# A change to a kernel

A Trainium2 kernel in raw Bass. Each change is traced through the code before it is run; then its result is given, and at the end why.

## The inputs

The reference program's inputs, by name, type and shape:

~~~text
L0_attn_x: float32 [2, 512, 256]
L0_attn_Wq: float32 [256, 256]
L0_attn_bq: float32 [256]
L0_attn_Wk: float32 [64, 256]
L0_attn_bk: float32 [64]
L0_attn_Wv: float32 [64, 256]
L0_attn_bv: float32 [64]
L0_attn_Wo: float32 [256, 256]
L0_attn_bo: float32 [256]
L0_ffn_w_gate: float32 [256, 8]
L0_ffn_w1: float32 [8, 256, 1024]
L0_ffn_w2: float32 [8, 1024, 256]
L0_c: float32 [2, 256]
L0_wmod: float32 [256, 1536]
~~~

## The kernel

This version passes the check below. Parts that the changes do not touch are left out, as marked.

~~~python
from contextlib import ExitStack
import concourse.bass as bass
from concourse import mybir
F32 = mybir.dt.float32
BF16 = mybir.dt.bfloat16
I32 = mybir.dt.int32
ALU = mybir.AluOpType
ACT = mybir.ActivationFunctionType
AX_X = mybir.AxisListType.X
P = 128
def adaln_attention_moe_kernel(nc, x, c_t, wmod, wkqv_t, bkq, bv, wo_t, bo, w_gate, w1, w2,
                               rope_cos, rope_sin, rope_rot, out):
    B = c_t.shape[1]
    S, D = x.shape
    T = S // B
    HD = 8
    HQ = D // HD
    HKV = bv.shape[0] // HD
    G = HQ // HKV
    NG = B * HKV
    E, _, F = w1.shape
    CAP = S // E
    DC = D // P
    NT = S // P
    TB = T // P
# ... lines 26 to 30 left out
    TAGS = 4
# ... lines 32 to 38 left out
    assert (P, T, TB, G, DC, CAP, NG % SLOTS) == (128, 512, 4, 4, 2, P, 0)
    mod_dram = nc.dram_tensor("mod_scratch", (4, B, D), F32, kind="Internal").ap()
    qx_dram = nc.dram_tensor("qx_scratch", (B * HQ, HD * COMBOS, T), BF16, kind="Internal").ap()
    kx_dram = nc.dram_tensor("kx_scratch", (NG, HD * COMBOS, T), BF16, kind="Internal").ap()
    routed_dram = nc.dram_tensor("routed_scratch", (E * CAP, D + TAGS), F32, kind="Internal").ap()
    x1_dram = nc.dram_tensor("x1_scratch", (S, D), F32, kind="Internal").ap()
    with ExitStack() as ctx:
        def sb(name, shape, dt):
            return ctx.enter_context(nc.sbuf_tensor("sb_" + name, shape, dt))
        def sem(name):
            return ctx.enter_context(nc.semaphore(name))
        bank = [ctx.enter_context(nc.psum_tensor(f"bank{i}", [P, 512], F32)) for i in range(8)]
        max_bank, exp_bank, o_bank, tr_bank = bank[0:4], bank[4:6], bank[6], bank[7]
        B_TILES = -(-(HKV + HQ) * HD // P)
        TILE_ROWS = [min(P, (HKV + HQ) * HD - n * P) for n in range(B_TILES)] * B
        Q_ROW = HKV * HD
        PROJ_BANK = [4, 5, 3, 6, 4, 5]
        ROT_BANK = [7, 2, 0, 7, 6, 4]
        ROWS_BANK = [1, 7]
        V_BANK = [6, 5]
        X_BANK = [0, 1, 4, 5]
        CHUNK = DC * F
        wbuf = sb("experts", [P, 2 * E * CHUNK], F32)
        pbuf = sb("probs", [P, 2 * G * T], F32)
        qx = sb("qx", [P, SLOTS, G, T], BF16)
        kx = sb("kx", [P, SLOTS, T], BF16)
        xres = sb("x", [P, NT, D], F32)
# ... lines 66 to 68 left out
        rows = sb("mod_rows", [P, 4, B, D], F32)
        osb = sb("o_sbuf", [P, T], F32)
# ... lines 71 to 73 left out
        wg_sb = sb("w_gate", [P, DC, E], F32)
# ... lines 75 to 77 left out
        ident = sb("ident", [P, P], F32)
        ident_h = sb("ident_h", [P, P], BF16)
        before = sb("before", [P, P], BF16)
# ... lines 81 to 86 left out
        stats = sb("stats", [P, NT, 6], F32)
        meanvar = sb("meanvar", [P, NT, 2], F32)
        rstd = sb("rstd", [P, NT], F32)
        minus_half = sb("minus_half", [P, NT], F32)
        negmax = sb("negmax", [P, 2, G * TB], F32)
        negparts = sb("negparts", [P, 2, G * TB], BF16)
        shift_rows = sb("shift_rows", [2 * G * TB, 2, P], BF16)
        rden = sb("rden", [P, TB, G], F32)
        expert_no = sb("expert_no", [P, NT, E], F32)
        g_work = sb("g_work", [P, 2, NT, E], F32)
        g_one = sb("g_one", [P, 8, NT], F32)
        onehot = sb("onehot", [P, NT, E], BF16)
        gate_e, is_top = g_work[:, 0], g_work[:, 1]
        one = sb("one", [P, 1], F32)
# ... lines 101 to 106 stand in the diff
            at[0] += words
            assert at[0] <= 2 * E * CHUNK
            return wbuf[:, at[0] - words:at[0]]
        wmod_sb = early(DC * CH * D).rearrange("p (c n) -> p c n", c=DC)
        NKQV = (HQ + 2 * HKV) * HD
        wkqv_sb = early(DC * NKQV).rearrange("p (c n) -> p c n", c=DC)
        at[0] = 8 * CHUNK
        b0_words = [[early(T) for _ in range(3)] for _ in range(3)]
        b0_parts = [early(PARTS * T // 2).bitcast(BF16).rearrange("p (a t) -> p a t", a=PARTS)
                    for _ in range(3)]
        assert at[0] >= 9 * CHUNK
# ... lines 118 to 126 stand in the diff
        HALF = S * D // P
        h2_at = 2 * (E - 1) * CHUNK + HALF // B
        h2x = wbuf[:, h2_at:h2_at + NT * (D + TAGS)].rearrange("p (t d) -> p t d", t=NT)
# ... lines 130 to 135 stand in the diff
        gain, share = (kx[:].rearrange("p a b -> p (a b)").bitcast(F32)[:, k * D:(k + 1) * D] for k in range(2))
        x1_slots = vx[:].rearrange("p g c -> p (g c)")[:, 0:2 * D].rearrange("p (a d) -> p a d", a=2)
# ... lines 138 to 143 stand in the diff
        w2_sb = [wbuf[:, (2 * e + 1) * CHUNK:(2 * e + 2) * CHUNK].rearrange("p (t d) -> p t d", t=FT)
                 for e in range(E)]
        w1_v = w1.rearrange("e (c p) f -> e p c f", p=P)
        w2_v = w2.rearrange("e (t p) d -> e p t d", p=P)
        x_v = x.rearrange("(t p) d -> p t d", p=P)
        out_v = out.rearrange("(t p) d -> p t d", p=P)
        def q_rows(b, lo, hi):
            return qx_dram[b * HQ + lo:b * HQ + hi].rearrange("h (d r a) t -> (h d) r (a t)", r=PARTS, a=PARTS)
        def k_rows(b):
            return kx_dram[b * HKV:(b + 1) * HKV].rearrange("h (d a r) t -> (h d) a r t", r=PARTS, a=PARTS)
        def copies(ap):
            return ap.unsqueeze(1).to_broadcast([ap.shape[0], PARTS, ap.shape[1]])
        def q_parts(b, lo, hi):
            row = Q_ROW + lo * HD
            tile, row = B_TILES * b + row // P, row % P
            return copies(tile_parts[tile].rearrange("p a t -> p (a t)")[row:row + (hi - lo) * HD])
        Q_ENDS = [((n + 1) * P - Q_ROW) // HD for n in range(B_TILES - 1)] + [HQ]
        c_in, wmod_in, wmod_rest_in, wkqv_in, bias_in, rope_in, wo_in = map(
            sem, ("c_in", "wmod_in", "wmod_rest_in", "wkqv_in", "bias_in", "rope_in", "wo_in"))
        x_in = [sem(f"x_in{b}") for b in range(B)]
        consts = sem("consts")
        ident_done, masks_done, rows_clear = sem("ident_done"), sem("masks_done"), sem("rows_clear")
        routed_zero, zeros_done, o_clear = map(
            sem, ("routed_zero", "zeros_done", "o_clear"))
        c_exp_done, silu_done, mod_done, mod_saved = map(
            sem, ("c_exp_done", "silu_done", "mod_done", "mod_saved"))
        stats_done = sem("stats_done")
        var_done, rstd_done, xn_done = map(sem, ("var_done", "rstd_done", "xn_done"))
        xT_done, hT_by_dve, hT_by_act = map(sem, ("xT_done", "hT_by_dve", "hT_by_act"))
        proj_done, v_proj_done, biased, rotated = map(
            sem, ("proj_done", "v_proj_done", "biased", "rotated"))
        rot_read, rot_copied, vx_done = map(sem, ("rot_read", "rot_copied", "vx_done"))
# ... lines 176 to 182 left out
        mod_written, rows_in = sem("mod_written"), sem("rows_in")
# ... lines 184 to 187 left out
        a_done, max_done, b_done, exp_done, pv_done = map(
            sem, ("a_done", "max_done", "b_done", "exp_done", "pv_done"))
        neg_hi, neg_done, negT_done, shift_saved = map(
            sem, ("neg_hi", "neg_done", "negT_done", "shift_saved"))
        vs_done, o_saved, oT_done, rden_done, norm_done = map(
            sem, ("vs_done", "o_saved", "oT_done", "rden_done", "norm_done"))
        h2_norm, rT_saved, gate_tagged = map(
            sem, ("h2_norm", "rT_saved", "gate_tagged"))
        w_in = [sem(f"w_in{k}") for k in range(2)]
        aT_done, aT_by_dve, aT_by_act, wo_done = map(
            sem, ("aT_done", "aT_by_dve", "aT_by_act", "wo_done"))
        var2_done, rstd2_done, h2_done, h2T_done, h2T_by_dve, h2T_by_act = map(
            sem, ("var2_done", "rstd2_done", "h2_done", "h2T_done", "h2T_by_dve", "h2T_by_act"))
        logits_done, gate_sub, gate_exp, onehot_done, count_done = map(
            sem, ("logits_done", "gate_sub", "gate_exp", "onehot_done", "count_done"))
        slots_done, scattered, rT_done = map(sem, ("slots_done", "scattered", "rT_done"))
        routed_in = [sem(f"routed_in{k}") for k in range(E)]
# ... lines 205 to 211 stand in the diff
        x1_in = [sem(f"x1_in{k}") for k in range(2)]
        y_out = [sem(f"y_out{k}") for k in range(2)]
        block = ctx.enter_context(nc.Block())
        TURNS = (NG - 4) // SLOTS
        @block.sync
        def _(sp):
            sp.dma_start(cT[:], c_t.rearrange("(c p) b -> p c b", p=P)).then_inc(c_in, 16)
            sp.dma_start(xres[:, 0:TB, :], x_v[:, 0:TB, :]).then_inc(x_in[0], 16)
            wmod_v = wmod.rearrange("(c p) n -> p c n", p=P)
            sp.dma_start(wmod_sb[:, :, 0:2 * D], wmod_v[:, :, 0:2 * D]).then_inc(wmod_in, 16)
            sp.dma_start(wkqv_sb, wkqv_t.rearrange("(c p) n -> p c n", p=P)).then_inc(wkqv_in, 16)
# ... lines 223 to 229 stand in the diff
            sp.dma_start(wmod_sb[:, :, 2 * D:], wmod_v[:, :, 2 * D:]).then_inc(wmod_rest_in, 16)
            sp.dma_start(bv_sb[:], bv.rearrange("(a n) -> a n", a=1).to_broadcast([P, HKV * HD])).then_inc(vo_bias_in, 16)
            sp.dma_start(bo_sb[:], bo.rearrange("(a n) -> a n", a=1).to_broadcast([P, D])).then_inc(vo_bias_in, 16)
            sp.dma_start(wo_sb[:], wo_t.rearrange("(c p) n -> p c n", p=P)).then_inc(wo_in, 16)
            sp.dma_start(wg_sb[:], w_gate.rearrange("(c p) n -> p c n", p=P)).then_inc(wo_in, 16)
            sp.wait_ge(consts, 2)
            sp.wait_ge(rows_clear, 1)
            for a in range(PARTS):
                sp.wait_ge(split_by_dve, a + 1)
# ... lines 239 to 261 left out
            def period(it, v, load=True, shift=True, expert=True):
# ... lines 263 to 272 left out
                if v % 2:
                    sp.dma_start(wbuf[:, bass.ds(g * CHUNK, CHUNK)].rearrange("p (c f) -> p c f", c=DC),
                                 w1_v[2 * it + (1 + v) // 2]).then_inc(w_in[0], 16)
                else:
                    sp.dma_start(wbuf[:, bass.ds(g * CHUNK, CHUNK)].rearrange("p (t d) -> p t d", t=FT),
                                 w2_v[2 * it + v // 2]).then_inc(w_in[1], 16)
            period(-1, 3)
            sp.wait_ge(rows_copied, 3)
            sp.dma_start(mod_dram.rearrange("m b d -> b m d"),
                         mod_pair.rearrange("b (m d) -> b m d", m=4)).then_inc(mod_written, 16)
            sp.wait_ge(mod_written, 16)
# ... lines 284 to 289 stand in the diff
            period(TURNS, 0, load=False)
            period(TURNS, 1, load=False, expert=False)
            x1_v = x1_dram.rearrange("(t p) d -> p t d", p=P)
            for b in range(B):
                ts = slice(b * TB, (b + 1) * TB)
                sp.wait_ge(x1_done, TB // 2 * (b + 1))
                sp.dma_start(x1_v[:, ts, :], xres[:, ts, :]).then_inc(x1_written, 16)
                sp.dma_start(out_v[:, ts, :], xres[:, ts, :]).then_inc(x1_out, 16)
            sp.wait_ge(scattered, 16 * NT)
            for e in range(E):
                sp.dma_start(routed[:, e, :], routed_dram[e * CAP:(e + 1) * CAP, :]).then_inc(routed_in[e], 16)
            sp.dma_start(w1_sb[E - 1], w1_v[E - 1]).then_inc(w7_in, 16)
            sp.dma_start(w2_sb[E - 1], w2_v[E - 1]).then_inc(w7_in, 16)
            sp.wait_ge(x1_out, 16 * B)
        @block.gpsimd
        def _(pool):
            step = [0]
            def link(ins):
                step[0] += 1
                ins.then_inc(pool_step, 1)
                pool.wait_ge(pool_step, step[0])
            link(nc.gpsimd.memset(ident[:], 0.0))
            nc.gpsimd.affine_select(out=ident[:], in_=ident[:], compare_op=ALU.not_equal, fill=1.0,
                                    base=0, pattern=[[-1, P]], channel_multiplier=1).then_inc(ident_done, 1)
# ... lines 314 to 317 left out
            for b in range(B):
                ts = slice(b * TB, (b + 1) * TB)
                pool.wait_ge(var_done, b + 1)
                nc.gpsimd.tensor_tensor(rstd[:, ts], rstd[:, ts], minus_half[:, ts],
                                        ALU.pow).then_inc(rstd_done, 1)
                pool.wait_ge(rstd_done, b + 1)
            pool.wait_ge(ident_done, 1)
            link(nc.gpsimd.tensor_copy(ident_h[:], ident[:]))
            link(nc.gpsimd.memset(ones_h[:], 1.0))
            nc.gpsimd.affine_select(out=before[:], in_=ones_h[:], compare_op=ALU.is_gt, fill=0.0,
                                    base=0, pattern=[[1, P]], channel_multiplier=-1).then_inc(masks_done, 1)
            pool.wait_ge(masks_done, 1)
# ... lines 330 to 335 stand in the diff
                biased_w, turned_w, sum_w = (w[0:r, :] for w in tile_words[n])
                part = tile_parts[n]
                pool.wait_ge(rot_copied, n - 1)
                link(nc.gpsimd.tensor_tensor(turned_w, turned_w, sin_sb[0:r, :], ALU.mult))
                link(nc.gpsimd.tensor_tensor(sum_w, biased_w, cos_sb[0:r, :], ALU.mult))
                link(nc.gpsimd.tensor_tensor(sum_w, sum_w, turned_w, ALU.add))
                link(nc.gpsimd.tensor_copy(part[0:r, 0, :], sum_w))
                link(nc.gpsimd.tensor_tensor(sum_w, sum_w, part[0:r, 0, :], ALU.subtract))
                link(nc.gpsimd.tensor_copy(part[0:r, 1, :], sum_w))
# ... lines 345 to 356 left out
            pool.wait_ge(rows_in, 16)
            pool.wait_ge(vo_bias_in, 32)
            sign = ga_bo[:].rearrange("p b d -> p (b d)")
            for m in (0, 3):
                gate = rows[:, m].rearrange("p b d -> p (b d)")
                link(nc.gpsimd.tensor_scalar(sign, gate, 0.0, 2.0, ALU.is_ge, ALU.mult))
                link(nc.gpsimd.tensor_scalar(sign, sign, -1.0, None, ALU.add))
# ... lines 364 to 367 left out
            for b in range(B):
                nc.gpsimd.tensor_tensor(wo_ga[:, b], wo_sb[:], rows[:, 0, b].unsqueeze(1).to_broadcast([P, DC, D]),
                                        ALU.mult).then_inc(wo_scaled, 1)
                pool.wait_ge(wo_scaled, b + 1)
            for b in range(B):
                link(nc.gpsimd.tensor_tensor(ga_bo[:, b], rows[:, 0, b], bo_sb[:], ALU.mult))
                for t in range(b * TB, (b + 1) * TB):
                    nc.gpsimd.tensor_tensor(xres[:, t], xres[:, t], ga_bo[:, b], ALU.add).then_inc(xg_done, 1)
# ... lines 376 to 379 left out
            nc.gpsimd.iota(h2x[:, :, D:D + 1], pattern=[[-P, NT], [0, 1]], base=FAR, channel_multiplier=-1,
                           allow_small_or_imprecise_dtypes=True).then_inc(tags_done, 1)
            pool.wait_ge(tags_done, 1)
            pool.dma_start(routed_dram.rearrange("(p e) d -> p e d", p=P),
                           zeros_row[:].unsqueeze(1).to_broadcast([P, E, D + TAGS])).then_inc(routed_zero, 16)
            for b in range(B):
                ts = slice(b * TB, (b + 1) * TB)
                pool.wait_ge(var2_done, b + 1)
                nc.gpsimd.tensor_tensor(rstd[:, ts], rstd[:, ts], minus_half[:, ts],
                                        ALU.pow).then_inc(rstd2_done, 1)
                pool.wait_ge(rstd2_done, b + 1)
            pool.wait_ge(routed_zero, 16)
            for b in range(B):
                pool.wait_ge(h2_done, b + 1)
                pool.wait_ge(slots_done, b + 1)
                for t in range(b * TB, (b + 1) * TB):
# ... lines 396 to 401 stand in the diff
            pool.wait_ge(x1_written, 16 * B)
            def gather(e):
                pool.wait_ge(token_done, e + 1)
                if e >= 2:
                    pool.wait_ge(y_scaled, e - 1)
                pool.indirect_dma_start(
                    x1_slots[:, e % 2, :], None, x1_dram[:, :],
                    bass.IndirectOffsetOnAxis(ap=token_of[:, e:e + 1], axis=0),
                    bounds_check=S - 1, oob_is_err=False).then_inc(x1_in[e % 2], 16)
# ... lines 411 to 413 left out
            for e in range(E):
# ... lines 415 to 418 left out
                if e + 2 < E:
                    gather(e + 2)
            for k in range(2):
                pool.wait_ge(y_out[k], 16 * (E // 2))
        @block.scalar
        def _(act):
            act.wait_ge(c_in, 16)
            nc.scalar.activation(c_exp[:], cT[:], ACT.Exp, scale=-1.0).then_inc(c_exp_done, 1)
            def modulate(b, c):
                act.wait_ge(mod_saved, 2)
                act.wait_ge(xT_done, 2 * b + c + 1)
                nc.scalar.activation(hT[:, c, b * T:(b + 1) * T], bank[X_BANK[2 * b + c]][:], ACT.Identity,
                                     bias=mod_shift[:, c, b:b + 1],
                                     scale=mod_scale[:, c, b:b + 1]).then_inc(hT_by_act, 1)
            def add_bias(n):
# ... lines 434 to 437 left out
                nc.scalar.activation(tile_words[n][0][0:r, :], bank[PROJ_BANK[n]][0:r, :], ACT.Identity,
                                     bias=bkq_sb[0:r, n % B_TILES:n % B_TILES + 1]).then_inc(biased, 1)
            def copy_rotated(n):
                r = TILE_ROWS[n]
                act.wait_ge(rotated, n + 1)
                nc.scalar.copy(tile_words[n][1][0:r, :], bank[ROT_BANK[n]][0:r, :]).then_inc(rot_copied, 1)
            def copy_rows(half):
                act.wait_ge(rows_done, half + 1)
                src = bank[ROWS_BANK[half]][0:B, :]
                dst = mod_pair[:, half * 2 * D:(half + 1) * 2 * D]
                if half == 0:
                    nc.scalar.copy(dst, src).then_inc(rows_copied, 1)
                else:
                    nc.scalar.activation(dst[:, 0:D], src[:, 0:D], ACT.Identity,
                                         bias=one[0:B]).then_inc(rows_copied, 1)
                    nc.scalar.copy(dst[:, D:], src[:, D:]).then_inc(rows_copied, 1)
# ... lines 454 to 478 left out
            def save_o(steps):
                act.wait_ge(pv_done, steps)
                nc.scalar.copy(osb[:], o_bank[:]).then_inc(o_saved, 1)
            period(-1, 3)
            with act.Fori(0, TURNS) as it:
                for v in range(SLOTS):
                    period(it, v)
            for v in range(3):
                period(TURNS, v)
            save_o(4 * NG)
            def gate_exps(b):
                act.wait_ge(gate_sub, b + 1)
                e_b = gate_e[:, b * TB:(b + 1) * TB]
                nc.scalar.activation(e_b, e_b, ACT.Exp).then_inc(gate_exp, 1)
# ... lines 493 to 503 stand in the diff
                    if e >= 2 and k == 0:
                        act.wait_ge(y_done, e - 1)
                    nc.scalar.activation(
                        gelu[:, e % 2, k * FT // 2:(k + 1) * FT // 2, :].rearrange("p f s -> p (f s)"),
                        bank[2 * (e % 2) + k][:], ACT.Gelu_apprx_tanh).then_inc(gelu_done, 1)
        @block.vector
        def _(dve):
            step = [0]
            def link(ins):
# ... lines 513 to 527 left out
            def norm_stats(b, done, round, taken=0):
# ... lines 529 to 533 left out
                ts = slice(b * TB, (b + 1) * TB)
                nc.vector.tensor_scalar(rstd[:, ts], meanvar[:, ts, 1], EPS, None, ALU.add).then_inc(done, 1)
# ... lines 536 to 544 left out
            mod_ps = bank[7][:, 0:2 * DC * B].rearrange("p (m c b) -> p m c b", m=2, c=DC)
# ... lines 546 to 549 left out
            nc.vector.tensor_scalar(hT[:, 0, 0:T], bank[X_BANK[0]][:], mod_scale[:, 0, 0:1], mod_shift[:, 0, 0:1],
                                    ALU.mult, ALU.add).then_inc(hT_by_dve, 1)
            dve.wait_ge(x_in[1], 16)
            norm_stats(1, var_done, 0)
            def rope_split(n):
# ... lines 555 to 558 left out
                link(nc.vector.tensor_tensor(sum_w, biased_w, cos_sb[0:r, :], ALU.mult))
                dve.wait_ge(rotated, n + 1)
                rotated_ps = nc.vector.tensor_tensor(turned_w, bank[ROT_BANK[n]][0:r, :], sin_sb[0:r, :], ALU.mult)
                rotated_ps.then_inc(rot_read, 1)
                dve.wait_ge(rot_read, n + 1)
                link(nc.vector.tensor_tensor(sum_w, sum_w, turned_w, ALU.add))
# ... lines 565 to 571 left out
            def save_v(b):
# ... lines 573 to 575 left out
                for k in range(TB):
                    nc.vector.tensor_tensor(
                        dst[:, :, k, :],
                        bank[V_BANK[b]][:, k * HKV * HD:(k + 1) * HKV * HD].rearrange("p (h d) -> p h d", h=HKV),
                        bv_sb[:].rearrange("p (h d) -> p h d", h=HKV), ALU.add).then_inc(vx_done, 1)
            dve.wait_ge(rope_in, 48)
# ... lines 582 to 585 left out
            def take_max(count, buf, col, i):
                dve.wait_ge(a_done, count)
                nc.vector.tensor_reduce(negmax[:, buf, col:col + 1], max_bank[i][:], AX_X, ALU.max,
# ... lines 589 to 605 left out
            def norm(g, it, u):
# ... lines 607 to 610 left out
                nc.vector.tensor_tensor(
                    attn[:, it, :, u * G * HD:(u + 1) * G * HD].rearrange("p q (i d) -> p q i d", i=G),
                    o[:, :, :, 0:HD], rden[:].unsqueeze(3).to_broadcast([P, TB, G, HD]),
# ... lines 614 to 651 left out
            def residual(k, from_bank):
                b = 2 * k // TB
                dve.wait_ge(wo_done, k + 1)
                if k == 0:
                    dve.wait_ge(xg_done, NT)
                y = bank[from_bank][:].rearrange("p (t d) -> p t d", t=2)
                ts = slice(2 * k, 2 * k + 2)
                nc.vector.tensor_tensor(xres[:, ts, :], xres[:, ts, :], y, ALU.add).then_inc(x1_done, 1)
                dve.wait_ge(x1_done, k + 1)
            def modulate_rows(b):
                ts = slice(b * TB, (b + 1) * TB)
                dve.wait_ge(h2T_done, DC * (b + 1))
                link(nc.vector.tensor_tensor(h2[:, ts], h2[:, ts],
                                             rows[:, 2, b].unsqueeze(1).to_broadcast([P, TB, D]), ALU.mult))
                nc.vector.tensor_tensor(h2[:, ts], h2[:, ts],
                                        rows[:, 1, b].unsqueeze(1).to_broadcast([P, TB, D]),
                                        ALU.add).then_inc(h2_done, 1)
            def over_e(ap):
                return ap.unsqueeze(2).to_broadcast([P, TB, E])
            def of_batch(b):
                ts = slice(b * TB, (b + 1) * TB)
                return [gate_e[:, ts], is_top[:, ts]] + [g_one[:, k, ts] for k in range(7)]
            def start_gates(b):
                gates, tops, top = of_batch(b)[0:3]
                logits = bank[2][:, 0:TB * E].rearrange("p (t e) -> p t e", e=E)
# ... lines 677 to 679 left out
            def choose(b):
                gates, tops, top, total, best, place, number, over, gate = of_batch(b)
                dve.wait_ge(gate_exp, b + 1)
                nc.vector.tensor_reduce(total, gates, AX_X, ALU.add).then_inc(exps_taken, 1)
# ... lines 684 to 688 left out
                link(nc.vector.tensor_tensor(tops, gates, over_e(gate), ALU.is_equal))
                link(nc.vector.tensor_tensor(tops, tops, expert_no[:, b * TB:(b + 1) * TB], ALU.mult))
                link(nc.vector.tensor_reduce(best, tops, AX_X, ALU.max))
                nc.vector.tensor_tensor(onehot[:, b * TB:(b + 1) * TB], tops, over_e(best),
                                        ALU.is_equal).then_inc(onehot_done, 1)
                link(nc.vector.tensor_scalar(number, best, -float(CAP), float(E * CAP), ALU.mult, ALU.add))
                dve.wait_ge(tags_done, 1)
                nc.vector.tensor_copy(h2x[:, b * TB:(b + 1) * TB, D + 1 + b], gate).then_inc(gate_tagged, 1)
            def place_tokens(b):
                gates, tops, top, total, best, place, number, over, gate = of_batch(b)
                ts = slice(b * TB, (b + 1) * TB)
                dve.wait_ge(count_done, b + 1)
                counts = bank[3][:, 0:TB * E].rearrange("p (t e) -> p t e", e=E)
                dve.wait_ge(onehot_done, b + 1)
                link(nc.vector.tensor_tensor(tops, counts, onehot[:, ts], ALU.mult))
                link(nc.vector.tensor_reduce(place, tops, AX_X, ALU.add))
                nc.vector.tensor_scalar(over, place, float(CAP), float(FAR), ALU.is_ge,
                                        ALU.mult).then_inc(place_taken, 1)
                nc.vector.tensor_tensor(number, place, number, ALU.add).then_inc(place_taken, 1)
# ... lines 708 to 713 stand in the diff
            dve.wait_ge(cols_done, 1)
            nc.vector.tensor_copy(h2_cols[:].rearrange("p a b c -> p (a b c)"),
                                  bank[2][:, 0:2 * B * DC]).then_inc(cols_saved, 1)
            residual(0, 3)
            row_stats(range(2))
            residual(1, 2)
            norm_stats(0, var2_done, 1, taken=2)
            dve.wait_ge(aT_done, 3)
            nc.vector.tensor_copy(attnT[2], bank[1][:]).then_inc(aT_by_dve, 1)
            period(TURNS, 2, second=False, third=False)
            normalise(0, h2, rstd2_done, h2_norm)
            dve.wait_ge(cols_saved, 1)
            for c in range(DC):
                dve.wait_ge(h2T_done, c + 1)
                nc.vector.tensor_scalar(h2T[:, 0, c, :], bank[c][:], h2_cols[:, 1, 0, c:c + 1],
                                        h2_cols[:, 0, 0, c:c + 1], ALU.mult, ALU.add).then_inc(h2T_by_dve, 1)
            modulate_rows(0)
            start_gates(0)
            norm(NG - 1, TURNS, 3)
            choose(0)
            residual(2, 4)
            row_stats(range(TB, TB + 2))
            residual(3, 5)
            norm_stats(1, var2_done, 1, taken=2)
            place_tokens(0)
            normalise(1, h2, rstd2_done, h2_norm)
            modulate_rows(1)
# ... lines 741 to 751 stand in the diff
            take_routed(0)
            take_routed(1)
            take_routed(2)
            for e in range(E):
                g0, g1 = routed[:, e, D + 1:D + 2], routed[:, e, D + 2:D + 3]
                if e > 0:
                    dve.wait_ge(y_scaled, e)
                nc.vector.tensor_scalar(share, rows[:, 3, 0], g0, None, ALU.mult).then_inc(gain_done, 1)
                dve.wait_ge(gain_done, 2 * e + 1)
                nc.vector.scalar_tensor_tensor(out=gain, in0=rows[:, 3, 1], scalar=g1, in1=share,
                                               op0=ALU.mult, op1=ALU.add).then_inc(gain_done, 1)
# ... lines 763 to 766 left out
                nc.vector.tensor_tensor(y_slots[:, e % 2, :], bank[4 + e % 2][:, 0:D], gain,
# ... lines 768 to 770 left out
                nc.vector.tensor_tensor(y_slots[:, e % 2, :], y_slots[:, e % 2, :], x1_slots[:, e % 2, :],
                                        ALU.add).then_inc(y_scaled, 1)
                if e + 3 < E:
                    take_routed(e + 3)
        @block.tensor
        def _(pe):
            def keep_clock(times, to=3, blocks=4):
                for _ in range(times):
                    nc.tensor.matmul(bank[to][:, 0:blocks * P].rearrange("p (t q) -> p t q", t=blocks), ident[:],
                                     ident[:].unsqueeze(1).to_broadcast([P, blocks, P]), start=True, stop=True)
            pe.wait_ge(ident_done, 1)
            keep_clock(3)
            pe.wait_ge(silu_done, 1)
            pe.wait_ge(wmod_in, 16)
            for m in range(2):
                for c in range(DC):
                    col = (m * DC + c) * B
                    for k in range(DC):
                        last = nc.tensor.matmul(bank[7][:, col:col + B],
                                                wmod_sb[:, k, m * D + c * P:m * D + (c + 1) * P],
                                                silu[:, k, :], start=(k == 0), stop=(k == DC - 1))
            last.then_inc(mod_done, 1)
            def transpose_x(b):
                for c in range(DC):
                    for t in range(TB):
                        if c == 0:
                            pe.wait_ge(xn_done, TB * b + t + 1)
                        last = nc.tensor.transpose(bank[X_BANK[DC * b + c]][:, t * P:(t + 1) * P],
                                                   xn[:, TB * b + t, c * P:(c + 1) * P], ident[:])
                    last.then_inc(xT_done, 1)
            def project(n):
                b, r, lo = n // B_TILES, TILE_ROWS[n], n % B_TILES * P
                for c in range(DC):
                    last = nc.tensor.matmul(bank[PROJ_BANK[n]][0:r, :], wkqv_sb[:, c, lo:lo + r],
                                            hT[:, c, b * T:(b + 1) * T], start=(c == 0), stop=(c == DC - 1))
                last.then_inc(proj_done, 1)
            def project_v(b):
                for t in range(TB):
                    for c in range(DC):
                        s0 = b * T + t * P
                        last = nc.tensor.matmul(bank[V_BANK[b]][:, t * HKV * HD:(t + 1) * HKV * HD],
                                                hT[:, c, s0:s0 + P], wkqv_sb[:, c, (HQ + HKV) * HD:],
                                                start=(c == 0), stop=(c == DC - 1))
                last.then_inc(v_proj_done, 1)
            def rotate(n):
                r = TILE_ROWS[n]
                pe.wait_ge(biased, n + 1)
                nc.tensor.matmul(bank[ROT_BANK[n]][0:r, :], rot_sb[0:r, 0:r], tile_words[n][0][0:r, :],
                                 start=True, stop=True).then_inc(rotated, 1)
            def mod_rows(half):
                for c in range(DC):
                    last = nc.tensor.matmul(bank[ROWS_BANK[half]][0:B, :], silu[:, c, :],
                                            wmod_sb[:, c, (2 + 2 * half) * D:(4 + 2 * half) * D],
                                            start=(c == 0), stop=(c == DC - 1))
                last.then_inc(rows_done, 1)
            keep_clock(1)
            transpose_x(0)
            keep_clock(2)
            pe.wait_ge(wkqv_in, 16)
            pe.wait_ge(rope_in, 48)
# ... lines 831 to 875 left out
            def values(steps, slot, j):
                pe.wait_ge(exp_done, 4 * steps)
                for i in range(G):
                    last = nc.tensor.matmul(o_bank[32 * i:32 * i + HD + 1, :], vs[:, slot, j, :],
                                            probs[:, j % 2, i, :], start=(j == 0), stop=(j == TB - 1))
                last.then_inc(pv_done, 1)
# ... lines 882 to 884 left out
            def transpose_o():
                for q in range(TB):
                    last = nc.tensor.transpose(tr_bank[:, q * P:(q + 1) * P], osb[:, q * P:(q + 1) * P], ident[:])
                last.then_inc(oT_done, 1)
            def transpose_attn(k, to):
                for q in range(TB):
                    last = nc.tensor.transpose(bank[to][:, q * P:(q + 1) * P], attn[:, k, q, :], ident[:])
                last.then_inc(aT_done, 1)
            def wo_product(k, to):
                b = 2 * k // TB
                for t in range(2 * k, 2 * k + 2):
                    q = t % TB
                    for c in range(DC):
                        last = nc.tensor.matmul(bank[to][:, (t % 2) * D:(t % 2 + 1) * D],
                                                attnT[DC * b + c][:, q * P:(q + 1) * P], wo_ga[:, b, c, :],
                                                start=(c == 0), stop=(c == DC - 1))
                last.then_inc(wo_done, 1)
            def transpose_h2(b):
                for t in range(TB):
                    pe.wait_ge(h2_norm, TB * b + t + 1)
                    for c in range(DC):
                        last = nc.tensor.transpose(bank[c][:, t * P:(t + 1) * P],
# ... lines 907 to 917 stand in the diff
                        last = nc.tensor.matmul(bank[2][:, t * E:(t + 1) * E], h2T[:, b, c, t * P:(t + 1) * P],
                                                wg_sb[:, c, :], start=(c == 0), stop=(c == DC - 1))
                last.then_inc(logits_done, 1)
            def count(b):
                pe.wait_ge(onehot_done, b + 1)
                nc.tensor.matmul(bank[3][:, 0:TB * E], before[:],
                                 onehot[:, b * TB:(b + 1) * TB, :].rearrange("p t e -> p (t e)"),
                                 start=True, stop=False)
                for t in range(b * TB + TB - 1):
                    first = max(t + 1 - b * TB, 0)
                    last = nc.tensor.matmul(
                        bank[3][:, first * E:TB * E].rearrange("p (t e) -> p t e", e=E), ones_h[:],
                        onehot[:, t:t + 1, :].to_broadcast([P, TB - first, E]), start=False,
                        stop=(t == b * TB + TB - 2))
                last.then_inc(count_done, 1)
            def first_batch(piece):
# ... lines 934 to 946 stand in the diff
                    wo_product(0, 3)
                elif piece == 2:
                    pe.wait_ge(cols_saved, 1)
                    wo_product(1, 2)
                    pe.wait_ge(norm_done, NG // B + TB)
                    transpose_attn(2, 1)
                elif piece == 4:
                    pe.wait_ge(aT_by_dve, DC + 1)
                    transpose_h2(0)
                elif piece == 5:
                    pe.wait_ge(x1_done, 2)
                    pe.wait_ge(h2T_by_dve, DC)
                    logits(0)
                    keep_clock(1, to=0)
# ... lines 961 to 1010 left out
            pe.wait_ge(masks_done, 2)
# ... lines 1012 to 1040 left out
            keep_clock(1, to=0)
# ... lines 1042 to 1044 left out
            keep_clock(1, to=6)
            pe.wait_ge(norm_done, NG)
            transpose_attn(3, 0)
            keep_clock(1, to=6)
# ... lines 1049 to 1051 left out
            wo_product(3, 5)
            count(0)
            keep_clock(2, to=6)
            pe.wait_ge(var2_done, 2)
            keep_clock(2, to=6)
            transpose_h2(1)
            keep_clock(1, to=6)
            pe.wait_ge(h2T_by_act, DC)
            pe.wait_ge(gate_sub, 1)
            logits(1)
# ... lines 1062 to 1084 stand in the diff
                    pe.wait_ge(w7_in, 32)
                for k in range(2):
                    for f in range(FT // 2):
                        f0 = (k * FT // 2 + f) * P
                        for c in range(DC):
                            last = nc.tensor.matmul(bank[2 * (e % 2) + k][:, f * P:(f + 1) * P],
                                                    w1_sb[e][:, c, f0:f0 + P],
                                                    routedT[:, c, e * CAP:(e + 1) * CAP],
                                                    start=(c == 0), stop=(c == DC - 1))
                    last.then_inc(h_done, 1)
            def expert_out(e):
                pe.wait_ge(gelu_done, 2 * e + 2)
                if e >= 2:
                    pe.wait_ge(y_saved, e - 1)
                for f in range(FT):
                    last = nc.tensor.matmul(bank[4 + e % 2][:, 0:D], gelu[:, e % 2, f, :], w2_sb[e][:, f, :],
# ... lines 1101 to 1108 stand in the diff
                    transpose_routed(e + 2)
                expert_out(e)
def kernel(L0_attn_x, L0_attn_Wq, L0_attn_bq, L0_attn_Wk, L0_attn_bk, L0_attn_Wv, L0_attn_bv, L0_attn_Wo,
           L0_attn_bo, L0_ffn_w_gate, L0_ffn_w1, L0_ffn_w2, L0_c, L0_wmod):
    import numpy as np
    import concourse.bacc as bacc
    from concourse.bass_utils import run_bass_kernel_spmd
    a = {k: np.asarray(v) for k, v in dict(
        x=L0_attn_x, wq=L0_attn_Wq, bq=L0_attn_bq, wk=L0_attn_Wk, bk=L0_attn_bk, wv=L0_attn_Wv,
        bv=L0_attn_bv, wo=L0_attn_Wo, bo=L0_attn_bo, w_gate=L0_ffn_w_gate, w1=L0_ffn_w1, w2=L0_ffn_w2,
        c=L0_c, wmod=L0_wmod).items()}
    B, T, D = a["x"].shape
    HD = 8
    inv = (1.0 / np.float32(10000.0) ** (np.arange(0, HD, 2, dtype=np.float32) / np.float32(HD))).astype(np.float32)
    angle = np.tile((inv[:, None] * np.arange(T, dtype=np.float32)[None, :]).astype(np.float32), (2 * P // HD, 1))
    turn = np.zeros((P, P), np.float32)
    for row in range(P):
        if row % HD < HD // 2:
            turn[row + HD // 2, row] = -1.0
        else:
            turn[row - HD // 2, row] = 1.0
    arrays = {
        "x": a["x"].reshape(B * T, D),
        "c_t": np.ascontiguousarray(a["c"].T),
        "wmod": a["wmod"],
        "wkqv_t": np.ascontiguousarray(np.concatenate([a["wk"], a["wq"], a["wv"]], 0).T),
        "bkq": np.concatenate([a["bk"], a["bq"]], 0), "bv": a["bv"],
        "wo_t": np.ascontiguousarray(a["wo"].T),
        "bo": a["bo"], "w_gate": a["w_gate"], "w1": a["w1"], "w2": a["w2"],
        "rope_cos": np.cos(angle), "rope_sin": np.sin(angle), "rope_rot": turn,
# ... lines 1139 to 1142 left out
    out = nc.dram_tensor("out_0", (B * T, D), F32, kind="ExternalOutput").ap()
    adaln_attention_moe_kernel(nc, out=out, **args)
    r = run_bass_kernel_spmd(nc, [{n + "_in": v for n, v in arrays.items()}], core_ids=[0])
    return r.results[0]["out_0"].reshape(B, T, D)
~~~

## The check

Each version is built for the chip and then run in the instruction-level simulator with its race detector on. The run must end, and the outputs must be finite and agree with the reference within bounds. A version can fail by a data race, a semaphore race, a deadlock, NaN or inf, wrong values, a read of memory that it has not written, or a refusal by the build. The simulator fills memory that was never written with NaN and refuses most reads of bytes that still belong to an earlier tile. The race detector takes semaphore waits and drains, with what follows from them, as order. Queue order serves between TensorE's matmuls and transposes, except in the row-tile case below; on another engine it does not order a compute instruction's write after an earlier compute instruction's read, whatever the distance. It also counts as data races, when nothing orders them, two engines on one PSUM bank and 32-partition quadrant, reads included; two matmuls from different row tiles of one tiling mode into one bank and quadrant; and two Pool instructions in which different Q7 cores both read or both write the same 16 partitions, the cores being counted from each operand's start partition. A wait on an engine's compute instruction covers its earlier compute instructions. Most reads of SBUF or PSUM bytes last written under another tensor's name are refused, padding included.

## Change 1, to the kernel above

~~~diff
--- before.py
+++ after.py
@@ -101,6 +101,7 @@
         ga_bo = sb("ga_bo", [P, B, D], F32)
         zeros_row = sb("zeros_row", [P, D + TAGS], F32)
         token_of = sb("token_of", [P, E], I32)
+        slot_no = sb("slot_no", [P, CAP], F32)
         slot_i = sb("slot_i", [P, NT], I32)
         at = [6 * CHUNK]
         def early(words):
@@ -118,9 +119,8 @@
         b1_words = [[early(T) for _ in range(3)] for _ in range(3)]
         b1_parts = [early(PARTS * T // 2).bitcast(BF16).rearrange("p (a t) -> p a t", a=PARTS)
                     for _ in range(3)]
-        cos_sb, sin_sb = early(T), early(T)
+        cos_sb, sin_sb, rot_sb = early(T), early(T), early(P)
         mod_pair = early(4 * D)[0:B]
-        rot_sb = sb("rot", [P, P], F32)
         tile_words, tile_parts = b0_words + b1_words, b0_parts + b1_parts
         xn = pbuf[:, 0:S * D // P].rearrange("p (t d) -> p t d", t=NT)
         hT = attn[:].rearrange("p a b c -> p (a b c)").rearrange("p (c s) -> p c s", c=DC)
@@ -130,6 +130,8 @@
         h2 = h2x[:, :, 0:D]
         attnT = [wbuf[:, h2_at - 2 * T:h2_at - T], wbuf[:, h2_at - T:h2_at],
                  wbuf[:, h2_at + NT * (D + TAGS):h2_at + NT * (D + TAGS) + T], pbuf[:, 2 * G * T - T:]]
+        rows_at = h2_at + NT * (D + TAGS) + T
+        cols_rows = wbuf[0:2 * B * DC, rows_at:rows_at + P]
         qx_words = qx[:].rearrange("p a b c -> p (a b c)").bitcast(F32)
         h2T = qx_words[:, 0:HALF].rearrange("p (b c s) -> p b c s", b=B, c=DC)
         gelu = qx_words[:, HALF:2 * HALF].rearrange("p (a f s) -> p a f s", a=2, f=FT)
@@ -138,6 +140,7 @@
         y_slots = osb[:, :].rearrange("p (a d) -> p a d", a=2)
         routed = pbuf[:, 0:E * (D + TAGS)].rearrange("p (e d) -> p e d", e=E)
         routedT = hT
+        picks = pbuf[:, E * (D + TAGS):E * (D + TAGS) + NT * CAP].rearrange("p (t s) -> p t s", t=NT)
         probs = pbuf[:].rearrange("p (a i t) -> p a i t", a=2, i=G)
         w1_sb = [wbuf[:, 2 * e * CHUNK:(2 * e + 1) * CHUNK].rearrange("p (c f) -> p c f", c=DC)
                  for e in range(E)]
@@ -205,7 +208,11 @@
         w7_in, tags_done = sem("w7_in"), sem("tags_done")
         h_done, gelu_done, y_done, y_saved = map(sem, ("h_done", "gelu_done", "y_done", "y_saved"))
         x1_done, x1_written, x1_out = map(sem, ("x1_done", "x1_written", "x1_out"))
-        wo_scaled, cols_done, cols_saved = map(sem, ("wo_scaled", "cols_done", "cols_saved"))
+        wo_scaled, cols_in, cols_done, cols_saved = map(
+            sem, ("wo_scaled", "cols_in", "cols_done", "cols_saved"))
+        slot_kept, picks_by_pool, picks_by_dve, first_by_dve, first_by_act = map(
+            sem, ("slot_kept", "picks_by_pool", "picks_by_dve", "first_by_dve", "first_by_act"))
+        first_done = sem("first_done")
         exps_taken, place_taken = sem("exps_taken"), sem("place_taken")
         token_done, slots_clear, gain_done, y_scaled = map(
             sem, ("token_done", "slots_clear", "gain_done", "y_scaled"))
@@ -223,7 +230,7 @@
             for n in range(B_TILES):
                 sp.dma_start(bkq_sb[0:TILE_ROWS[n], n:n + 1],
                              bkq[n * P:n * P + TILE_ROWS[n]].rearrange("(p a) -> p a", a=1)).then_inc(bias_in, 16)
-            sp.dma_start(rot_sb[:], rope_rot).then_inc(rope_in, 16)
+            sp.dma_start(rot_sb, rope_rot).then_inc(rope_in, 16)
             sp.dma_start(cos_sb, rope_cos).then_inc(rope_in, 16)
             sp.dma_start(sin_sb, rope_sin).then_inc(rope_in, 16)
             sp.dma_start(xres[:, TB:, :], x_v[:, TB:, :]).then_inc(x_in[1], 16)
@@ -284,6 +291,8 @@
             sp.dma_start(rows[:].rearrange("p m b d -> p (m b d)"),
                          mod_dram.rearrange("(a m) b d -> a (m b d)", a=1).to_broadcast([P, 4 * B * D])
                          ).then_inc(rows_in, 16)
+            sp.dma_start(cols_rows, mod_dram.rearrange("m b (c p) -> (m b c) p", p=P)[B * DC:3 * B * DC, :]
+                         ).then_inc(cols_in, 16)
             with sp.Fori(0, TURNS) as it:
                 for v in range(SLOTS):
                     period(it, v)
@@ -330,6 +339,9 @@
             nc.gpsimd.iota(expert_no[:], pattern=[[0, NT], [-1, E]], base=E, channel_multiplier=0,
                            allow_small_or_imprecise_dtypes=True).then_inc(masks_done, 1)
             pool.wait_ge(masks_done, 2)
+            nc.gpsimd.iota(slot_no[:], pattern=[[1, CAP]], base=0, channel_multiplier=0,
+                           allow_small_or_imprecise_dtypes=True).then_inc(masks_done, 1)
+            pool.wait_ge(masks_done, 3)
             pool.wait_ge(rope_in, 48)
             for n in range(2, 6):
                 r = TILE_ROWS[n]
@@ -396,6 +408,12 @@
                     pool.indirect_dma_start(
                         routed_dram[:, :], bass.IndirectOffsetOnAxis(ap=slot_i[:, t:t + 1], axis=0),
                         h2x[:, t, :], None, bounds_check=E * CAP - 1, oob_is_err=False).then_inc(scattered, 16)
+                if b == 0:
+                    pool.wait_ge(slot_kept, 1)
+                    for t in range(TB):
+                        nc.gpsimd.tensor_scalar(picks[:, t], slot_no[:], g_one[:, 7, t:t + 1], None,
+                                                ALU.is_equal).then_inc(picks_by_pool, 1)
+                        pool.wait_ge(picks_by_pool, t + 1)
             pool.wait_ge(vs_done, NG)
             nc.gpsimd.memset(x1_slots, 0.0).then_inc(slots_clear, 1)
             pool.wait_ge(slots_clear, 1)
@@ -493,11 +511,14 @@
             gate_exps(0)
             act.wait_ge(aT_done, 4)
             nc.scalar.copy(attnT[3], bank[0][:]).then_inc(aT_by_act, 1)
+            act.wait_ge(cols_saved, 1)
             for c in range(DC):
                 act.wait_ge(h2T_done, DC + c + 1)
                 nc.scalar.activation(h2T[:, 1, c, :], bank[c][:], ACT.Identity, bias=h2_cols[:, 0, 1, c:c + 1],
                                      scale=h2_cols[:, 1, 1, c:c + 1]).then_inc(h2T_by_act, 1)
             gate_exps(1)
+            act.wait_ge(first_done, 1)
+            nc.scalar.copy(routedT[:, 1, 0:CAP], bank[5][:, 0:CAP]).then_inc(first_by_act, 1)
             for e in range(E):
                 for k in range(2):
                     act.wait_ge(h_done, 2 * e + k + 1)
@@ -708,6 +729,7 @@
                 dve.wait_ge(place_taken, 2 * b + 2)
                 dve.wait_ge(gate_tagged, b + 1)
                 nc.vector.tensor_tensor(slot_i[:, ts], number, over, ALU.add).then_inc(slots_done, 1)
+                nc.vector.tensor_tensor(g_one[:, 7, ts], number, over, ALU.add).then_inc(slot_kept, 1)
             for c in range(DC):
                 dve.wait_ge(aT_done, c + 1)
                 nc.vector.tensor_copy(attnT[c], bank[c][:]).then_inc(aT_by_dve, 1)
@@ -741,11 +763,19 @@
             start_gates(1)
             choose(1)
             place_tokens(1)
+            dve.wait_ge(slot_kept, 2)
+            nc.vector.tensor_tensor(picks[:, TB:], g_one[:, 7, TB:].unsqueeze(2).to_broadcast([P, TB, CAP]),
+                                    slot_no[:].unsqueeze(1).to_broadcast([P, TB, CAP]),
+                                    ALU.is_equal).then_inc(picks_by_dve, 1)
+            dve.wait_ge(first_done, 1)
+            nc.vector.tensor_copy(routedT[:, 0, 0:CAP], bank[4][:, 0:CAP]).then_inc(first_by_dve, 1)
             def take_routed(e):
                 dve.wait_ge(routed_in[e], 16)
                 nc.vector.tensor_scalar(token_of[:, e:e + 1], routed[:, e, D:D + 1], -1.0, float(FAR),
                                         ALU.mult, ALU.add).then_inc(token_done, 1)
-                dve.wait_ge(rT_done, e + 1)
+                if e == 0:
+                    return
+                dve.wait_ge(rT_done, e)
                 nc.vector.tensor_copy(routedT[:, :, e * CAP:(e + 1) * CAP],
                                       bank[6 + e % 2][:, 0:DC * CAP].rearrange("p (c s) -> p c s", c=DC)
                                       ).then_inc(rT_saved, 1)
@@ -907,11 +937,6 @@
                                                    h2[:, TB * b + t, c * P:(c + 1) * P], ident[:])
                         if t == TB - 1:
                             last.then_inc(h2T_done, 1)
-            def column_of(row, col):
-                for c in range(DC):
-                    last = nc.tensor.matmul(bank[2][:, col + c:col + c + 1], row[:, c * P:(c + 1) * P],
-                                            ident[:, 0:1], start=True, stop=True)
-                return last
             def logits(b):
                 for t in range(TB):
                     for c in range(DC):
@@ -934,13 +959,11 @@
                 if piece == 0:
                     pe.wait_ge(max_done, 4 * TB * NG)
                     pe.wait_ge(norm_done, NG // B)
-                    pe.wait_ge(rows_in, 16)
+                    pe.wait_ge(cols_in, 16)
+                    nc.tensor.transpose(bank[2][:, 0:2 * B * DC], cols_rows,
+                                        ident[0:2 * B * DC, 0:2 * B * DC]).then_inc(cols_done, 1)
                     for c in range(DC):
                         transpose_attn(c, c)
-                    for m in range(2):
-                        for b in range(B):
-                            last = column_of(rows[:, 1 + m, b, :], (m * B + b) * DC)
-                    last.then_inc(cols_done, 1)
                 elif piece == 1:
                     pe.wait_ge(wo_scaled, B)
                     pe.wait_ge(aT_by_dve, DC)
@@ -1062,23 +1085,36 @@
             pe.wait_ge(gate_sub, 2)
             keep_clock(1, to=6)
             pe.wait_ge(slots_done, 1)
+            def pick_first(b):
+                pe.wait_ge(h2_done, b + 1)
+                for c in range(DC):
+                    for t in range(b * TB, (b + 1) * TB):
+                        last = nc.tensor.matmul(bank[4 + c][:, 0:CAP], h2[:, t, c * P:(c + 1) * P],
+                                                picks[:, t, :], start=(t == 0), stop=(t == NT - 1))
+                return last
+            pe.wait_ge(x1_done, NT // 2)
+            pe.wait_ge(picks_by_pool, TB)
+            pick_first(0)
             count(1)
-            keep_clock(9, to=6)
+            keep_clock(1, to=6)
+            pe.wait_ge(picks_by_dve, 1)
+            pick_first(1).then_inc(first_done, 1)
             def transpose_routed(e):
                 pe.wait_ge(routed_in[e], 16)
-                if e >= 2:
-                    pe.wait_ge(rT_saved, e - 1)
+                if e >= 3:
+                    pe.wait_ge(rT_saved, e - 2)
                 for c in range(DC):
                     last = nc.tensor.transpose(bank[6 + e % 2][:, c * P:(c + 1) * P],
                                                routed[:, e, c * P:(c + 1) * P], ident[:])
                 last.then_inc(rT_done, 1)
-            transpose_routed(0)
-            pe.wait_ge(slots_done, 2)
-            pe.wait_ge(x1_done, NT // 2)
             for k in range(2):
                 pe.wait_ge(w_in[k], 16 * (E - 1))
             def hidden(e):
-                pe.wait_ge(rT_saved, e + 1)
+                if e == 0:
+                    pe.wait_ge(first_by_dve, 1)
+                    pe.wait_ge(first_by_act, 1)
+                else:
+                    pe.wait_ge(rT_saved, e)
                 if e >= 2:
                     pe.wait_ge(gelu_done, 2 * e - 2)
                 if e == E - 1:
@@ -1101,8 +1137,11 @@
                                             start=(f == 0), stop=(f == FT - 1))
                 last.then_inc(y_done, 1)
             hidden(0)
+            expert_out(0)
             transpose_routed(1)
-            for e in range(E):
+            hidden(1)
+            transpose_routed(2)
+            for e in range(1, E):
                 if e + 1 < E:
                     hidden(e + 1)
                 if e + 2 < E:
~~~

### Trace

1. The diff, in order.
 - `slot_no` [P,128] F32 is added.
 - `rot_sb` moves from its own tensor into `wbuf`, after `sin_sb`; `mod_pair` shifts by 128 words.
 - `cols_rows` is a new 8-partition, 128-word slice of `wbuf`.
 - `picks` is a new 1024-word slice of `pbuf`.
 - Semaphores are added: `cols_in`, `slot_kept`, `picks_by_pool`, `picks_by_dve`, `first_by_dve`, `first_by_act`, `first_done`.
 - SP loads `cols_rows` from `mod_dram`.
 - Pool writes `slot_no` and batch 0's `picks`.
 - ACT waits `cols_saved` and copies bank 5 into `routedT`.
 - DVE keeps slots in `g_one[:,7]`, builds batch 1's `picks` and copies bank 4. `take_routed(0)` returns early and `rT_done` is renumbered.
 - PE replaces `column_of` by one transpose, adds `pick_first` into banks 4 and 5, drops `transpose_routed(0)` and `wait_ge(slots_done, 2)`, and reorders the experts.

2. Sizes. B=2, T=512, D=256, S=1024, E=8, NT=8. The gelu tile of two halves over 2048 words gives FT=8, so F=1024 and CHUNK=2048. `wbuf` holds 32768 words. The early area restarts at 16384. PARTS is in left-out lines; at 3 each batch takes 4608+2304 words, ending at 30208. Then cos and sin end at 31232, rot at 31360, `mod_pair` at 32384. This fits the assert. New SBUF is 512 bytes against 512 freed.

3. Who overlaps whom in `wbuf`? `h2_at` = 28672+1024 = 29696. `h2x` runs 29696..31776, `attnT[2]` 31776..32288, `cols_rows` 32288..32416. `cols_rows` shares words with `mod_pair` on partitions 0 and 1. SP issues its load after `sp.wait_ge(mod_written, 16)`, so the read of `mod_pair` has landed. That closes it. `rot_sb` lies in chunk 15, which only the last expert load and `h2x` reuse, both much later.

4. Is the transpose right? Rows 4..11 of `(m b c)` are m=1,2, giving column (m-1)*4+b*2+c, the same order as the removed `(m * B + b) * DC` plus c. Input is [8,128], identity [8,8], output [128,8] in bank 2. PE waits `cols_in` 16 and `max_done`. DVE still waits `cols_done`, and piece 2 waits `cols_saved` before reusing bank 2. Sound.

5. `picks` in `pbuf`: 8*260 = 2080, ending at 3104; `attnT[3]` starts at 3584 and `routed` ends at 2080. Old `probs` reads: DVE runs `norm(NG - 1, ...)`, which consumes the last attention output, before `place_tokens(0)`, and `slot_kept` follows. Batch 0's picks are therefore ordered after them, and batch 1's come later in DVE order after further waits.

6. Slot values. `number` = 1024-128*(8-e) = 128e, plus place, plus FAR on overflow. Equality with 0..127 selects exactly expert 0's kept tokens. `g_one` row 7 is outside `of_batch`'s `range(7)`. DVE waits `slot_kept` 2 before reading it; Pool waits 1 and reads only columns 0..3. The Pool comparison is on SBUF fp32 with a [P,1] scalar, which is legal.

7. Banks 4 and 5. `pe.wait_ge(x1_done, NT // 2)` is 4, so residuals 2 and 3 have read them. The group opens at t=0 and closes at t=7; between the halves PE writes only bank 3 (`count(1)`) and bank 6. The Trainium skill says `first_mm` clears bits over its own bank and quadrants, so those sums survive. DVE reads bank 4 and ACT bank 5, and `hidden(0)` waits for both before `expert_out(0)` and `expert_out(1)` rewrite them.

8. Removed `slots_done` 2. It protected banks 2 and 3 for `hidden(1)`. `picks_by_dve` comes after `place_tokens(1)` on DVE, so waiting for it covers those reads.

9. Expert counts. `transpose_routed(1)` makes `rT_done` 1; `take_routed(1)` waits 1 and makes `rT_saved` 1; `hidden(1)` waits 1. Middle: `transpose_routed(4)` waits `rT_saved` 2, which frees bank 6 from expert 2, and `take_routed(4)` waits `rT_done` 4. Last: `hidden(7)` waits `rT_saved` 7. `hidden(3)` needs `take_routed(3)`, which follows DVE's expert 0, and `expert_out(0)` already ran. No cycle appears. DVE's `first_done` wait needs only PE work that depends on earlier DVE instructions.

10. Readers of `h2`: did the new reads lengthen its life? `pick_first(b)` reads `h2[:, t, ...]`, in `wbuf` at 29696+260t. For b=1, t=4..7 these are words 30736 up to 31776. The next writer is SP:
 `sp.wait_ge(scattered, 16 * NT)`, then the `routed` loads, then `sp.dma_start(w1_sb[E - 1], ...)` over 28672..30720 and `sp.dma_start(w2_sb[E - 1], ...)` over 30720..32768. The second covers all of tiles 4..7.

11. Does anything order that write after `pick_first(1)`? SP waits `x1_done` 4, satisfied by DVE's residuals, and `scattered` 128, raised by Pool's scatters. Pool's batch 1 scatters wait `h2_done` 2 and `slots_done` 2. `slots_done` 2 comes from `place_tokens(1)`, which waits `count_done` 2. On PE, `pick_first(0)` precedes `count(1)`, so batch 0's reads are covered. `pick_first(1)` comes after `count(1)` and itself waits for `picks_by_dve`, issued after `slots_done` 2. Its completion raises `first_done`, awaited only by ACT and DVE. SP never waits on it, on `first_by_dve` or on `first_by_act`, and Pool does not either before the scatters. The SP lines from the `scattered` wait to the w7 loads are printed in full, and the `routed_in` loads are issued without waits for completion.

12. Could timing hide it? The scatters and routed loads make the DMA late, so the values may well come out right, but between PE's reads and a DMA's write the race detector takes only waits and drains, with what follows from them, as order. The read and the write of words 30736..31776 are unordered on every schedule. Previously the last PE reads of `h2` were `transpose_h2(1)`, ordered through `h2T_done` and `h2_done`; this lifetime extension is new.

13. Weighing. Layout, slot numbers, banks and the expert pipeline hold. The one fault found is the unordered reuse of `h2` by the `w2_sb[E - 1]` load against PE's `pick_first(1)`. A data race report is the forecast, ahead of any wrong value.

Verdict before the run: it fails with a data race (chance of passing: 4 in 100).

### Result

The version failed with a data race.

~~~text
RaceCondition: Single-core race (core 0)
WRITE(sb_experts) without proper synchronization with prior op READ(sb_experts) which is PE instruction #1013, but this WRITE is only synchronized with PE instructions through #1011. The current op is SDMA packets on HWDGE queue of SP (qSPDynamicHW) engines 0,1,2,3,4,5,6,7,8,9,10,11,12,13,14,15 (#100 on engine 0).
Prior Instruction I-3333 :  PE Matmult wait:S[h2_done]>=2 out=[dt.float32@bank4_set:[[512, 128], [1, 128]]] in=[dt.float32@sb_probs_set+2592:[[4096, 128], [1, 128]], dt.float32@sb_experts_set+30736:[[32768, 128], [1, 128]]] start_tensor_calc=False stop_tensor_calc=False tile_size=(128, 128) tile_position=(0, 0) 
Current Instruction I-260 :  SP DMACopy out=[dt.float32@sb_experts_set+30720:[[32768, 128], [256, 8], [1, 256]]] in=[dt.float32@w2_in_set+1835008:[[256, 128], [32768, 8], [1, 256]]] queue=qSPDynamicHW mode=Copy oob_is_err=True cce_op=AluOpType.bypass single_packet=False ant_dge_precooked=True  update:S[w7_in]+=16
~~~

## Trying a fix

Step 11 found it: the READ, PE #1013 (I-3333), is `pick_first(1)`'s first matmul, at word 30736 into bank 4; the WRITE, I-260, is the `w2_sb[E - 1]` load from 30720, synchronized only through #1011. SP needs `first_done` before that load; `w1_sb[E - 1]` stops at 30720.

~~~diff
--- before.py
+++ after.py
@@ -309,4 +309,5 @@
                 sp.dma_start(routed[:, e, :], routed_dram[e * CAP:(e + 1) * CAP, :]).then_inc(routed_in[e], 16)
             sp.dma_start(w1_sb[E - 1], w1_v[E - 1]).then_inc(w7_in, 16)
+            sp.wait_ge(first_done, 1)
             sp.dma_start(w2_sb[E - 1], w2_v[E - 1]).then_inc(w7_in, 16)
             sp.wait_ge(x1_out, 16 * B)
~~~

`first_done` rises on the last matmul of `pick_first(1)`, so the wait covers every read of words 30736 to 31776. Its count is 1 and nothing lowers it. No cycle appears: the `routed` loads are issued earlier, and PE needs `w7_in` only in `hidden(E - 1)`. The remaining risk is a second fault later in the renumbered expert pipeline; its printed counts and bank reuse recount cleanly. Chance of passing: 90 in 100.

The patched version passed the check.

The run confirms that the wait cures the fault in the simulator; the patched version was not run on a chip. The forecast's "the wait covers every read of words 30736 to 31776" is too wide: the Pool scatters' DMA reads of `h2x` there are covered by `scattered`. The patch gives up the overlap of the last `w2` load with `pick_first(1)`; the `w1` load, issued before the new wait, does not wait for `first_done`.

## Why change 1 failed

Nothing but a semaphore orders PE's reads before the write of a DMA that SP issues, as the Trainium skill's DMA and overview pages say; matmuls complete in program order, by its TensorE page, so the last one's increment covers the group. A chip has the same hazard: weights landing early could corrupt expert 0's input.

The trace in hindsight. The forecast before the first run was right, by the right cause. Step 10 set the word ranges side by side and step 11 decided it by following `scattered` back to `count_done` 2 on PE. The picks offset in the message agrees with step 5's layout: 2080 + 4*128 is 2592.

Step 3 is false in "chunk 15, which only the last expert load and `h2x` reuse": chunk 15 is 30720 to 32768 and also holds `attnT[2]` at 31776 to 32288 and `cols_rows` at 32288 to 32416. Neither touches `rot_sb` at 31232 to 31360, so its conclusion stands. Step 10 takes the reads of `pick_first(1)` up to 31776, the end of `h2x`; they skip each tile's four tag words and end at 31772, still inside the `w2` load.

Step 2 assumed PARTS is 3, from left-out lines. Step 12's remark on timing was a guess, which no run tested. The patched version's pass supports steps 4 to 9 for the simulator.

To carry over. When a change adds a late read of a buffer whose words a DMA or another engine writes later, trace the waits before that write back to the reading engine and check that at least one of them covers the new last read, not just an earlier instruction there.
